# A change to a kernel

A Trainium2 kernel in raw Bass. Each change is traced through the code before it is run; then its result is given, and at the end why.

## The inputs

From the reference program:

~~~python
kernel_name = 'mk_adaln_d2_jaxref_r8_0af8b9'
~~~

The reference program's inputs, by name, type and shape:

~~~text
L0_attn_x: float32 [4, 1024, 128]
L0_attn_qkv_w: float32 [128, 384]
L0_attn_qkv_b: float32 [384]
L0_attn_out_w: float32 [128, 128]
L0_attn_out_b: float32 [128]
L0_attn_proj: float32 [16, 8, 64]
L0_ffn_Wr: float32 [128, 64]
L0_ffn_br: float32 [64]
L0_ffn_Wup: float32 [64, 128, 32]
L0_ffn_bup: float32 [64, 32]
L0_ffn_Wgate: float32 [64, 128, 32]
L0_ffn_bgate: float32 [64, 32]
L0_ffn_Wdown: float32 [64, 32, 128]
L0_ffn_bdown: float32 [64, 128]
L0_c: float32 [4, 128]
L0_wmod: float32 [128, 768]
L1_attn_W_qkv: float32 [384, 128]
L1_attn_W_out: float32 [128, 128]
L1_attn_b_out: float32 [128]
L1_ffn_w_gate: float32 [352, 128]
L1_ffn_w_up: float32 [352, 128]
L1_ffn_w_down: float32 [128, 352]
L1_c: float32 [4, 128]
L1_wmod: float32 [128, 768]
~~~

## The kernel

This version passes the check below. Parts that the changes do not touch are left out, as marked.

~~~python
from contextlib import ExitStack
import concourse.bass as bass
from concourse import mybir
F32 = mybir.dt.float32
F16 = mybir.dt.float16
BF16 = mybir.dt.bfloat16
U32 = mybir.dt.uint32
ALU = mybir.AluOpType
ACT = mybir.ActivationFunctionType
AX = mybir.AxisListType
ds = bass.ds
P = 128
NB = 4
L = 1024
T = NB * L
ST = 512
NC = L // P
WS = 64.0
NH, HD, MF = 16, 8, 64
E, HH = 64, 32
GS, NG = 64, T // 64
BUDGET = NG * 16
EBLK = E * HH // P
# ... lines 24 to 28 left out
QW = 6 * P + I_FF
class Chain:
    def __init__(self, eng, sem, turn=None, per=0, first=0):
        self.eng, self.sem, self.turn, self.per, self.n, self.first = eng, sem, turn, per, 0, first
    def __call__(self, ins):
        self.n += 1
        ins.then_inc(self.sem, 1)
        base = 0 if self.turn is None else self.turn * self.per
        self.eng.wait_ge(self.sem, base + self.first + self.n)
    def end(self):
        assert self.turn is None or self.n == self.per, self.n
# ... lines 40 to 45 left out
def by_block(ap):
    return ap.unsqueeze(2).to_broadcast([P, ap.shape[1], 16])
def fp4_scales(nc, step, src, n, w):
    sc, rc = w["sc"][:, 0:n // 16], w["rc"][:, 0:n // 16]
    mx = w.get("mx", sc)
    step(nc.vector.tensor_reduce(mx, blocks(src), AX.X, ALU.max, apply_absolute_value=True))
    step(nc.vector.scalar_tensor_tensor(sc, mx, 1.0 / 6.0, w["tiny"][:, 0:n // 16], ALU.mult, ALU.max))
    return nc.vector.reciprocal(rc, sc)
def fp4_divide(nc, src, n, w):
    return nc.vector.scalar_tensor_tensor(blocks(w["xn"][:, 0:n]), blocks(src), 1.0 - 2.0 ** -24,
                                          by_block(w["rc"][:, 0:n // 16]), ALU.mult, ALU.mult)
# ... lines 57 to 60 left out
def fp4_grid(nc, step, n, w):
    xn, m = w["xn"][:, 0:n], w["m"][:, 0:n]
    step(nc.vector.tensor_scalar(m.bitcast(U32), xn.bitcast(U32), 0x7F800000, None, ALU.bitwise_and))
    step(nc.vector.tensor_scalar(m, m, 1.0, 1.5 * 2.0 ** 22, ALU.max, ALU.mult))
    return nc.vector.tensor_tensor(xn, xn, m, ALU.add)
GRID_STEPS = 2
STEP = 2.0 ** 22
def fp4_square(nc, dst, xn):
    return nc.scalar.activation(dst, xn, ACT.Square, scale=(STEP / 6.0) ** 0.5)
def fp4_offset(nc, dst, square, least):
    return nc.scalar.activation(dst, square, ACT.Identity, bias=least[:])
def fp4_scale(nc, step, dst, n, w):
    xn = w["xn"][:, 0:n]
    step(nc.vector.tensor_tensor(xn, xn, w["m"][:, 0:n], ALU.subtract))
    return nc.vector.tensor_tensor(blocks(dst), blocks(xn), by_block(w["sc"][:, 0:n // 16]), ALU.mult)
SCALE_STEPS = 1
def fp4_quant(nc, step, src, dst, n, w):
# ... lines 78 to 87 stand in the diff
        def sb(name, shape, dt=F32):
            return ctx.enter_context(nc.sbuf_tensor(name, shape, dt))
        def scoped(stage, kept=()):
            taken = []
            def stand(dma=(), ahead=()):
                engines = (nc.sync, nc.scalar, nc.vector, nc.gpsimd)
                for i, h in enumerate(taken + list(ahead)):
                    engines[i % len(engines)].sem_inc(h, 16 if h in dma else FIRST)
                nc.all_engine_barrier()
# ... lines 97 to 108 left out
        banks = ctx.enter_context(nc.psum_tensor("bank", [P, 8, ST], F32))
        bank = [banks[:, i, :] for i in range(8)]
        XT = sb("XT", [P, T])
        Hhi, Hlo = sb("Hhi", [P, T], F16), sb("Hlo", [P, T], F16)
        ident = sb("ident", [P, P])
        mean_w = sb("mean_w", [P, P])
        centre_w = sb("centre_w", [P, P])
        eps_ln = sb("eps_ln", [P, 1])
        tiny = sb("tiny", [P, ST // P * I_FF // 16])
# ... lines 118 to 130 stand in the diff
        brb = sb("brb", [P, E])
        RS = sb("RS", [P, T // 2])
        keys = sb("keys", [P, T // 2])
        F2f = sb("F2", [P, T // 2])
        F2 = F2f[:].bitcast(F16)
        Wu = [sb(f"Wu{j}", [P, E * HH], F16) for j in "hl"]
        Wg = [sb(f"Wg{j}", [P, E * HH], F16) for j in "hl"]
        Wd = sb("Wd", [P, EBLK, P])
        bu, bg = sb("bu", [P, EBLK]), sb("bg", [P, EBLK])
        bd = [sb(f"bd{j}", [P, P], F16) for j in "hl"]
        spread = sb("spread", [P, EBLK, P], F16)
        ones16 = sb("ones16", [P, P], F16)
        W1 = [sb(f"W1{j}", [P, 3 * P], F16) for j in "hl"]
        Wo1 = sb("Wo1", [P, P])
        wgT, wuT = sb("wgT", [P, I_FF]), sb("wuT", [P, I_FF])
        wdT = sb("wdT", [P, 3, P])
        ahead = ExitStack()
        s_ahead = {n: ctx.enter_context(nc.semaphore("ahead_" + n)) for n in ("wzero", "preset", "wq", "ew", "wg")}
        n_ahead = dict.fromkeys(("wq", "ew", "wg"), 16)
        v1 = ahead.enter_context(nc.sbuf_tensor("v1", [P, 2, 2, 4, NH, 32], F32))
        wq_n, wu_f, wg_f = RS[:, 0:QW], keys[:], F2f[:]
        with ExitStack() as tmp:
            sem, stand = scoped(tmp)
            def tb(name, shape, dt=F32):
# ... lines 155 to 172 stand in the diff
                    eng.wait_ge(s_[name], FIRST + n)
            def cols(u):
                return slice(u * ST, (u + 1) * ST)
            stand(dma=[s_[n] for n in n_load] + s_x + [s_ahead[n] for n in n_ahead], ahead=s_ahead.values())
            with nc.allow_non_contiguous_dma("small transposed weights"), nc.Block() as block:
                @block.sync
                def _(sp):
# ... lines 180 to 198 stand in the diff
                        n_ahead[which] += 16
                    sp.wait_ge(s_x[NU - 1], 32)
                    sp.wait_ge(s_ahead["wzero"], FIRST + 1)
                    for i, w in enumerate((w_gate, w_up)):
# ... lines 203 to 213 stand in the diff
                    step = Chain(pool, s_["const"], first=FIRST)
                    step(nc.gpsimd.memset(ident[:], 1.0))
                    step(nc.gpsimd.affine_select(out=ident[:], in_=ident[:], compare_op=ALU.is_equal, fill=0.0,
# ... lines 217 to 224 stand in the diff
                        tri = causal[P // 2 * half:P // 2 * half + P // 2, :]
                        step(nc.gpsimd.affine_select(out=tri, in_=tri, compare_op=ALU.is_ge, fill=0.0, base=0,
                                                     pattern=[[1, P // 2]], channel_multiplier=-1))
                    step(nc.gpsimd.memset(identb[:], 1.0))
                    step(nc.gpsimd.affine_select(out=identb[:], in_=identb[:], compare_op=ALU.is_equal, fill=0.0,
                                                 base=0, pattern=[[-1, P]], channel_multiplier=1))
                    step(nc.gpsimd.memset(above[:], 0.0))
                    for half in range(2):
                        tri = above[P // 2 * half:P // 2 * half + P // 2, :]
                        step(nc.gpsimd.affine_select(out=tri, in_=tri, compare_op=ALU.is_ge, fill=-3e38, base=0,
# ... lines 235 to 258 stand in the diff
                        upto(act, "xn", u - 3)
# ... lines 260 to 299 stand in the diff
                        upto(pe, "ln", u - 1)
# ... lines 301 to 312 stand in the diff
                                    n = (l * 6 + j) * NB
# ... lines 314 to 371 stand in the diff
        size = 2
        while size <= SORTED_RUN:
            m = size // 2
            SORT_LOCAL.append((size, m > 1))
            while m > 1:
                SORT_LOCAL.append((m, False))
                m //= 2
            size *= 2
        MERGE = [(2 * SORTED_RUN >> i, i == 0) for i in range((2 * SORTED_RUN).bit_length() - 1)]
# ... lines 381 to 390 left out
        def sort_local(dve, a, stepped, base, pads, scores_in, first, last):
            held = HELD if a == 2 else None
            own = slice(a * SORTED_RUN, (a + 1) * SORTED_RUN)
            for i in range(first, last):
# ... lines 395 to 397 left out
                dve.wait_ge(stepped, base + i)
# ... lines 399 to 401 left out
        class Router:
            def __init__(self, tag, tmp, sem):
                def tb(name, shape):
                    return tmp.enter_context(nc.sbuf_tensor(f"{tag}_{name}", shape, F32))
                self.sq, self.xn, self.rs = (tb(n, [P, ST]) for n in ("sq", "xn", "rs"))
                self.hf = self.sq
                self.pr = tb("pr", [P, 4, E])
                self.mx, self.sm, self.rc = (tb(n, [P, 4]) for n in ("mx", "sm", "rc"))
                self.s = {n: sem(f"{tag}_{n}") for n in (
                    "cen", "sq", "xc", "var", "ln", "rs", "xn", "h", "hi", "lo", "r", "lg", "ex", "pr", "t", "td",
# ... lines 412 to 416 left out
            def centre(self, pe, ps, s, u):
                nc.tensor.matmul(ps, centre_w[:], XT[:, s * ST:(s + 1) * ST], start=True,
                                 stop=True).then_inc(self.s["cen"], 1)
            def variance(self, pe, ps, u):
                pe.wait_ge(*self.done(u, "sq"))
                nc.tensor.matmul(ps, mean_w[:], self.sq[:], start=True, stop=True).then_inc(self.s["var"], 1)
            def logits(self, pe, ps, s, u):
                pe.wait_ge(*self.done(u, "lo"))
# ... lines 425 to 434 left out
            def square(self, act, ps, u):
                if u > 0:
                    act.wait_ge(*self.done(u - 1, "lo"))
                act.wait_ge(*self.done(u, "cen"))
                nc.scalar.activation(self.sq[:], ps, ACT.Square).then_inc(self.s["sq"], 1)
            def log_variance(self, act, ps, u):
                if u > 0:
                    act.wait_ge(*self.done(u - 1, "xn"))
                act.wait_ge(*self.done(u, "var"))
                nc.scalar.activation(self.rs[:], ps, ACT.Ln, bias=eps_ln[:]).then_inc(self.s["ln"], 1)
            def inverse_root(self, act, u):
                act.wait_ge(*self.done(u, "ln"))
                nc.scalar.activation(self.rs[:], self.rs[:], ACT.Exp, scale=-0.5).then_inc(self.s["rs"], 1)
            def h_high(self, act, s, u):
                act.wait_ge(*self.done(u, "xn"))
                nc.scalar.activation(Hhi[:, s * ST:(s + 1) * ST], self.xn[:], ACT.Identity,
                                     bias=mod[:, 0, 3, s // 2:s // 2 + 1],
                                     scale=mod[:, 0, 4, s // 2:s // 2 + 1]).then_inc(self.s["hi"], 1)
            def exponent(self, act, u):
                act.wait_ge(*self.done(u, "lg"))
                nc.scalar.activation(self.pr[:], self.pr[:], ACT.Exp).then_inc(self.s["ex"], 1)
            def centred(self, act, ps, u):
                if u > 0:
                    act.wait_ge(*self.done(u - 1, "xn"))
                    act.wait_ge(*self.done(u - 1, "hi"))
                    act.wait_ge(*self.done(u - 1, "h"))
                act.wait_ge(*self.done(u, "cen"))
                nc.scalar.copy(self.xn[:], ps).then_inc(self.s["xc"], 1)
            def take_centred(self, dve, ps, u):
                if u > 0:
                    dve.wait_ge(*self.done(u - 1, "hi"))
                dve.wait_ge(*self.done(u, "sq"))
                nc.vector.tensor_copy(self.xn[:], ps).then_inc(self.s["xc"], 1)
            def normalise(self, dve, u):
                dve.wait_ge(*self.done(u, "xc"))
                dve.wait_ge(*self.done(u, "rs"))
                nc.vector.tensor_tensor(self.xn[:], self.xn[:], self.rs[:], ALU.mult).then_inc(self.s["xn"], 1)
            def modulate(self, eng, s, u, ops=nc.vector):
                b = s // 2
                eng.wait_ge(*self.done(u, "xn"))
                ops.tensor_scalar(self.hf[:], self.xn[:], mod[:, 0, 4, b:b + 1], mod[:, 0, 3, b:b + 1],
                                  ALU.mult, ALU.add).then_inc(self.s["h"], 1)
            def h_low(self, eng, s, u, ops=nc.vector):
                own = slice(s * ST, (s + 1) * ST)
                eng.wait_ge(*self.done(u, "hi"))
                eng.wait_ge(*self.done(u, "h"))
                ops.tensor_tensor(Hlo[:, own], self.hf[:], Hhi[:, own], ALU.subtract).then_inc(self.s["lo"], 1)
            def less_maximum(self, dve, ps, u):
# ... lines 483 to 491 left out
                nc.vector.tensor_tensor(lg[:], lg[:], self.mx[:].unsqueeze(2).to_broadcast([P, 4, E]),
                                        ALU.subtract).then_inc(self.s["lg"], 1)
# ... lines 494 to 504 left out
        def causal_attention():
            NCH, NU, HT = T // P, T // ST, P // 2
            with ExitStack() as tmp:
                sem, stand = scoped(tmp, kept=s_ahead.values())
                def tb(name, shape):
                    return tmp.enter_context(nc.sbuf_tensor("att_" + name, shape, F32))
# ... lines 511 to 518 left out
                cT, yt = tb("cT", [P, ST]), tb("yt", [P, ST])
# ... lines 520 to 534 left out
                n_load = dict.fromkeys(s_load, 16)
# ... lines 536 to 549 left out
                with nc.allow_non_contiguous_dma("small transposed weights"), nc.Block() as block:
                    @block.sync
                    def _(sp):
                        def load(which, dst, src):
                            sp.dma_start(dst, src).then_inc(s_load[which], 16)
                            n_load[which] += 16
# ... lines 556 to 564 left out
                    def _(pool):
# ... lines 566 to 573 left out
                        def residual(s):
                            cols = slice(s * ST, (s + 1) * ST)
# ... lines 576 to 582 left out
                    def _(pe):
# ... lines 584 to 589 left out
                        def project(s, i, ps):
                            cols = slice(s * ST, (s + 1) * ST)
# ... lines 592 to 788 left out
                        pe.wait_ge(*rt.logits_taken(NU - 2))
# ... lines 790 to 793 left out
                    def _(act):
                        def projected(s, i, ps):
# ... lines 796 to 798 left out
                            nc.scalar.activation((q, k)[i][s % 2][:], ps, ACT.Identity, bias=bqk[:, i:i + 1],
                                                 scale=1.0 / WS).then_inc(s_["qke"], 1)
# ... lines 801 to 824 left out
                        def finished(t):
                            act.wait_ge(s_["Y"], FIRST + t // 4)
                            act.wait_ge(s_["C"], FIRST + t + 1)
                            nc.scalar.copy(cT[:, t % 4 * P:(t % 4 + 1) * P], psM[:, 0:P]).then_inc(s_["cd"], 1)
                        def gated(s):
# ... lines 830 to 832 left out
                            nc.scalar.activation(yt[:], psX[0], ACT.Identity, bias=ga_bo[:, 0, s // 2:s // 2 + 1],
                                                 scale=mod[:, 0, 2, s // 2:s // 2 + 1]).then_inc(s_["yd"], 1)
                        def chunk(t):
                            s, ph = t // 4, t % 4
                            masked(t)
                            for r in range(4):
                                if r == 2 and ph == 3 and s > 0:
                                    rt.h_high(act, s - 1, s - 1)
# ... lines 841 to 847 left out
                            if ph in (1, 2) and s + 1 < NU:
                                projected(s + 1, ph - 1, psX[1])
                            outputs(t)
                            if t > 0:
                                finished(t - 1)
                            if ph == 2 and s > 0:
                                rt.log_variance(act, psX[0], s - 1)
                            if t + 1 < NCH:
                                keys_by_token(t + 1)
                            if ph == 2 and s > 0:
# ... lines 858 to 864 stand in the diff
                            features(0, r)
                        keys_by_token(0)
                        for t in range(NCH):
                            chunk(t)
                        finished(NCH - 1)
                        gated(NU - 1)
                    @block.vector
                    def _(dve):
                        def values(s, ps):
                            if s == 0:
                                dve.wait_ge(s_ahead["preset"], FIRST + 3)
# ... lines 876 to 878 left out
                            for j in range(2):
                                rows = slice(HT * j, HT * j + HT)
                                nc.vector.scalar_tensor_tensor(
                                    v1[rows, s % 2, j, :, :, 0:HD].rearrange("p c h e -> p (c h) e"),
                                    ps[rows].rearrange("p (a e) -> p a e", e=HD), 1.0 / WS,
                                    bv[rows].unsqueeze(1).to_broadcast([HT, 4, P]), ALU.mult,
                                    ALU.add).then_inc(s_["vd"], 1)
                        def masked(t):
# ... lines 887 to 889 left out
                            nc.vector.tensor_tensor(am[:, 0], heads,
                                                    causal[:].unsqueeze(1).to_broadcast([P, NH // 2, HT]),
                                                    ALU.mult).then_inc(s_["me"], 1)
                        def state(t, j):
# ... lines 894 to 904 left out
                            else:
                                ins = nc.vector.tensor_tensor(behind[:], before[:], added[j], ALU.add)
                            ins.then_inc(s_[f"Sv{j}"], 1)
                        def divide(t):
# ... lines 909 to 911 left out
                            nc.vector.tensor_scalar(den[:], res[:, :, HD], 1e-6, None, ALU.add).then_inc(s_["den"], 1)
                            dve.wait_ge(s_["den"], FIRST + t + 1)
                            nc.vector.reciprocal(rd[:], den[:]).then_inc(s_["rd"], 1)
# ... lines 915 to 935 left out
                        def weights(t):
# ... lines 937 to 943 left out
                            if t == 1:
# ... lines 945 to 955 left out
                                nc.vector.tensor_copy(gb_tile[:], mod[:, 1, 5, :].unsqueeze(2).to_broadcast(
                                    [P, NB, L // ST])).then_inc(s_["gates"], 1)
                            if t == 2:
                                dve.wait_ge(s_ahead["wq"], n_ahead["wq"])
# ... lines 960 to 970 left out
                            if t == 9:
                                dve.wait_ge(s_ahead["wg"], n_ahead["wg"])
# ... lines 973 to 983 left out
                        def chunk(t):
# ... lines 985 to 999 left out
                            if ph == 3 and s > 0:
                                if s == 1:
                                    dve.wait_ge(s_load["wr"], n_load["wr"])
# ... lines 1003 to 1014 left out
                        dve.wait_ge(s_["yd"], FIRST + NU)
                        nc.vector.tensor_tensor(XT[:, own], XT[:, own], yt[:], ALU.add).then_inc(s_["xu"], 1)
        def experts(sem, ug, at, spare, route_done, beside):
# ... lines 1018 to 1022 left out
            sq, rs, xn, hf = spare
# ... lines 1024 to 1028 left out
            s_D, s_dd, s_rec, s_y, s_x = (sem("ex_" + n) for n in ("D", "dd", "rec", "y", "x"))
            s_cen, s_sq, s_var, s_ln, s_rs, s_xn, s_h, s_hi, s_lo = (
                sem("ex_" + n) for n in ("cen", "sq", "var", "ln", "rs", "xn", "h", "hi", "lo"))
            def upto(eng, s, n):
                if not isinstance(n, int) or n > 0:
                    eng.wait_ge(s, FIRST + n)
# ... lines 1035 to 1041 left out
            def load(sp, t, j, part):
                own, base = parts[j % 2][part], 11 * (j // 2) + 6 * (j % 2)
                sp.dma_start(pg[j % 2][:, own, :], hidden[:, ds(t, 1), base + own.start:base + own.stop, :].rearrange(
                    "p t k c -> p (t k) c")).then_inc(s_pg[j % 2][part], 16)
# ... lines 1046 to 1069 left out
            def on_pe(pe):
                def centre(t):
                    upto(pe, s_x, t + 1)
                    upto(pe, s_xn, t)
                    nc.tensor.matmul(psC[:, :], centre_w[:], XT[:, ds(t * ST, ST)], start=True,
                                     stop=True).then_inc(s_cen, 1)
                def variance(t):
                    upto(pe, s_sq, t + 1)
                    nc.tensor.matmul(psV[:, :], mean_w[:], sq[:], start=True, stop=True).then_inc(s_var, 1)
                def tile(t, j, b, before):
                    cols = ds(t * ST, ST)
# ... lines 1081 to 1111 left out
            def on_act(act):
                def normal(t, b):
# ... lines 1114 to 1121 left out
                    nc.scalar.activation(Hhi[:, ds(t * ST, ST)], xn[:], ACT.Identity,
                                         bias=mod[:, 1, 0, ds(b, 1)],
                                         scale=mod[:, 1, 1, ds(b, 1)]).then_inc(s_hi, 1)
# ... lines 1125 to 1130 left out
            def on_dve(dve):
                def normalise(t, b):
                    upto(dve, s_rs, t + 1)
                    upto(dve, s_hi, t)
                    nc.vector.tensor_tensor(xn[:], psC[:, :], rs[:], ALU.mult).then_inc(s_xn, 1)
                    upto(dve, s_xn, t + 1)
                    upto(dve, s_lo, t)
                    nc.vector.tensor_scalar(hf[:], xn[:], mod[:, 1, 1, ds(b, 1)], mod[:, 1, 0, ds(b, 1)],
                                            ALU.mult, ALU.add).then_inc(s_h, 1)
                def h_low(t):
                    own = ds(t * ST, ST)
                    upto(dve, s_hi, t + 1)
                    upto(dve, s_h, t + 1)
                    nc.vector.tensor_tensor(Hlo[:, own], hf[:], Hhi[:, own], ALU.subtract).then_inc(s_lo, 1)
                def tile(t, j, b, before):
                    cols = ds(t * ST, ST)
                    for k in range(EBLK):
# ... lines 1148 to 1160 left out
                        if k in (2, 4, 6, 8):
                            part = slice((k // 2 - 1) * P, k // 2 * P)
# ... lines 1163 to 1180 left out
        def route():
# ... lines 1182 to 1195 left out
            with ExitStack() as tmp:
                sem, stand = scoped(tmp)
                def tb(name, shape, dt=F32):
                    return tmp.enter_context(nc.sbuf_tensor("so_" + name, shape, dt))
# ... lines 1200 to 1213 left out
                G, lo, pre, gm, chosen = (scr[:, 32 * i:32 * i + n] for i, n in enumerate((32, 1, 32, 32, 32)))
# ... lines 1215 to 1246 left out
                PIECES = ((0, ST), (ST, W))
# ... lines 1248 to 1255 left out
                def scores(dve, i):
                    cols = slice(*PIECES[i])
                    dve.wait_ge(s_le, FIRST + i + 1)
                    nc.vector.tensor_tensor(other[:, cols], other[:, cols], from_v[:, cols], ALU.mult).then_inc(s_fd, 1)
                def low_parts(dve, i):
                    cols = slice(*PIECES[i])
# ... lines 1262 to 1264 left out
                def high_parts(act, i):
                    cols = slice(*PIECES[i])
# ... lines 1267 to 1324 left out
                with nc.allow_low_precision("counts up to 2048, exact in float16"), nc.Block() as block:
                    @block.gpsimd
                    def _(pool):
# ... lines 1328 to 1334 left out
                        for h, o in ((a, z), (z, a)):
                            step(nc.gpsimd.memset(same_half[h, h], 1.0))
                            step(nc.gpsimd.memset(below[h, h], 1.0))
                            step(nc.gpsimd.affine_select(out=below[h, h], in_=below[h, h], compare_op=ALU.is_gt,
                                                         fill=0.0, base=0, pattern=[[1, E]], channel_multiplier=-1))
                            step(nc.gpsimd.memset(swap[h, o], 1.0))
                            step(nc.gpsimd.affine_select(out=swap[h, o], in_=swap[h, o], compare_op=ALU.is_equal,
                                                         fill=0.0, base=0, pattern=[[-1, E]], channel_multiplier=1))
# ... lines 1343 to 1598 left out
        def last_layer(H32):
            EPS = 1e-6
            NT, CH = T // ST, ST // P
            with ExitStack() as tmp:
                sem, stand = scoped(tmp)
                def tb(name, shape):
                    return tmp.enter_context(nc.sbuf_tensor("la_" + name, shape, F32))
# ... lines 1606 to 1619 left out
                def upto(eng, name, n):
                    if n > 0:
                        eng.wait_ge(s_[name], FIRST + n)
# ... lines 1623 to 1631 left out
                def ff(name, shape, dt=F32):
                    return tmp.enter_context(nc.sbuf_tensor("ff_" + name, shape, dt))
# ... lines 1634 to 1659 left out
                with nc.Block() as block:
# ... lines 1661 to 1668 left out
                            nc.gpsimd.tensor_tensor(w["xn"][:], w["xn"][:], mag_x[:], ALU.subtract).then_inc(s_zx, 1)
                            till(pool, s_zx, n + 1)
                            till(pool, s_T2, t)
                            nc.gpsimd.tensor_tensor(blocks(xq[:]), blocks(w["xn"][:]), by_block(w["sc"][:]),
                                                    ALU.mult).then_inc(s_xq, 1)
# ... lines 1674 to 1676 left out
                            nc.gpsimd.tensor_tensor(w["xn"][:], w["xn"][:], mag_h, ALU.subtract).then_inc(s_zh, 1)
                            till(pool, s_zh, t + 1)
                            till(pool, s_T3, t * 3)
                            nc.gpsimd.tensor_tensor(blocks(hq[:]), blocks(w["xn"][:]), by_block(w["sc"][:]),
                                                    ALU.mult).then_inc(s_hq, 1)
# ... lines 1682 to 1686 left out
                    def _(pe):
# ... lines 1688 to 1703 left out
                        def queries(t):
                            upto(pe, "ln", max(0, t - t % 2 - 3 + t % 2))
                            upto(pe, "qd", t)
                            cols = slice(t * ST, (t + 1) * ST)
# ... lines 1708 to 1731 left out
                        def centre(t):
                            upto(pe, "x", t + 1)
                            upto(pe, "xn", t if t < NT - 1 else t - 1)
                            nc.tensor.matmul(centred(t), centre_w[:], XT[:, t * ST:(t + 1) * ST], start=True,
                                             stop=True).then_inc(s_["cen"], 1)
                        def variance(t):
                            upto(pe, "sq", t + 1)
                            upto(pe, "ln", t)
                            upto(pe, "qd", min(NT, t + 4 - t % 2) if t % 2 == 0 else min(NT, t + 4))
                            nc.tensor.matmul(psQ, mean_w[:], squares(t), start=True, stop=True).then_inc(s_["var"], 1)
# ... lines 1742 to 1873 left out
                    def _(act):
# ... lines 1875 to 1883 left out
                        def gated(t):
                            upto(act, "t", t + 1)
                            upto(act, "x", t - 1)
                            nc.scalar.activation(ot[t % 2][:], psT, ACT.Identity, bias=ga_bo[:, 1, t // 2:t // 2 + 1],
                                                 scale=mod[:, 1, 2, t // 2:t // 2 + 1]).then_inc(s_["ot"], 1)
# ... lines 1889 to 1898 left out
                        def modulated(t):
                            b = t // 2
                            upto(act, "xn", t + 1)
                            nc.scalar.activation(H32[:, t * ST:(t + 1) * ST], xn[:], ACT.Identity,
                                                 bias=mod[:, 1, 3, b:b + 1], scale=mod[:, 1, 4, b:b + 1]).then_inc(s_["h"], 1)
# ... lines 1904 to 1935 left out
                        def silu(t, c):
# ... lines 1937 to 2021 left out
                    def _(dve):
                        def keys(g):
                            upto(dve, "v", g + 1)
                            upto(dve, "acc", g - 3)
                            nc.vector.tensor_scalar(kt[g % 4][:], psKV[g % 2].rearrange(
                                "p (i a e) -> p i a e", i=2, a=2)[:, :, 0, :], 0.0, WS * EPS, ALU.max,
                                ALU.add).then_inc(s_["k"], 1)
                        def queries(t):
                            upto(dve, "q", t + 1)
                            nc.vector.tensor_scalar(qT[:, t * ST:(t + 1) * ST], psQ, 0.0, WS * EPS, ALU.max,
                                                    ALU.add).then_inc(s_["qd"], 1)
# ... lines 2033 to 2041 left out
                        def divide(t):
# ... lines 2043 to 2048 left out
                            nc.vector.reciprocal(rd[:], dn[:]).then_inc(s_["rd"], 1)
# ... lines 2050 to 2056 left out
                        def add_x(t):
                            own = slice(t * ST, (t + 1) * ST)
                            upto(dve, "ot", t + 1)
                            nc.vector.tensor_tensor(XT[:, own], XT[:, own], ot[t % 2][:], ALU.add).then_inc(s_["x"], 1)
                        def normalise(t):
                            upto(dve, "rs", t + 1)
                            upto(dve, "h", t)
                            nc.vector.tensor_tensor(xn[:], centred(t), roots(t), ALU.mult).then_inc(s_["xn"], 1)
# ... lines 2065 to 2100 left out
                        def round_x(t):
                            till(dve, s_ax, t - BY_DVE + 1)
                            xn = work_x[t % 2]["xn"][:]
                            nc.vector.tensor_tensor(xn, xn, mag_x[:], ALU.add).then_inc(s_rx, 1)
# ... lines 2105 to 2116 left out
                        def round_hidden(t):
                            till(dve, s_ah, t + 1)
                            xn = work_h[t % 2]["xn"][:]
                            nc.vector.tensor_tensor(xn, xn, mag_h, ALU.add).then_inc(s_round, 1)
# ... lines 2121 to 2123 left out
                            step(nc.vector.tensor_tensor(w["xn"][:], w["xn"][:], mag_h, ALU.subtract))
                            till(dve, s_T3, t * 3)
                            nc.vector.tensor_tensor(blocks(hq[:]), blocks(w["xn"][:]), by_block(w["sc"][:]),
                                                    ALU.mult).then_inc(s_hq, 1)
                        def add_out(t):
# ... lines 2129 to 2131 left out
                            nc.vector.scalar_tensor_tensor(xo[:], psY[:, :], gate[:, t:t + 1], XT[:, t * ST:(t + 1) * ST],
                                                           ALU.mult, ALU.add).then_inc(s_xo, 1)
# ... lines 2134 to 2152 left out
                        def last_turns():
                            p, pp = NB - 1, NB - 2
                            summed(p)
                            normalise(2 * pp)
# ... lines 2157 to 2160 left out
                            normalise(2 * pp + 1)
# ... lines 2162 to 2166 left out
                            normalise(2 * p)
                            normalise(2 * p + 1)
# ... lines 2169 to 2176 left out
                        add_out(NT - 1)
                    @block.sync
                    def _(sp):
                        for t in range(NT):
                            sp.wait_ge(s_e4, FIRST + t + 1)
                            sp.dma_start(out_t[t * CH:(t + 1) * CH].rearrange("c p d -> p c d"), oo[:]).then_inc(s_out, 16)
                        sp.wait_ge(s_out, 16 + NT * 16)
        causal_attention()
        ahead.close()
# ... lines 2186 to 2205 stand in the diff
        dt = _mybir.dt.from_np(_np.dtype(dtype))
        args.append(nc.dram_tensor(f"out_{i}_dram", shape, dt, kind="ExternalOutput").ap())
    program(nc, *args)
    r = _run(nc, [arrays], core_ids=[0])
    return r.results[0]["out_0_dram"]
~~~

## The check

Each version is built for the chip and then run in the instruction-level simulator with its race detector on. The run must end, and the outputs must be finite and agree with the reference within bounds. A version can fail by a data race, a semaphore race, a deadlock, NaN or inf, wrong values, a read of memory that it has not written, or a refusal by the build. The simulator fills memory that was never written with NaN and refuses most reads of bytes that still belong to an earlier tile.

## Change 1, to the kernel above

~~~diff
--- before.py
+++ after.py
@@ -78,10 +78,9 @@
     step(fp4_normalise(nc, step, src, n, w))
     step(fp4_grid(nc, step, n, w))
     return fp4_scale(nc, step, dst, n, w)
-def program(nc, x, qkv_w, qkv_b, out_w, out_b, proj, Wr, br, Wup, bup, Wgate, bgate, Wdown, bdown,
-            c0, wmod0, W_qkv1, W_out1, b_out1, w_gate, w_up, w_down, c1, wmod1, out):
+def program(nc, x, conds, qkv_w, qkv_b, out_w, proj, Wr, br, Wup, bup, Wgate, bgate, Wdown, bdown,
+            wmod0, W_qkv1, W_out1, w_gate, w_up, w_down, wmod1, out):
     hidden = nc.dram_tensor("hidden", (P, T // ST, EBLK // 8 * 11, ST), F32, kind="Internal").ap()
-    x_t = x.rearrange("b (s p) d -> (b s) p d", p=P)
     out_t = out.rearrange("b (s p) d -> (b s) p d", p=P)
     ctx = ExitStack()
     with ctx:
@@ -118,13 +117,14 @@
         mod = sb("mod", [P, 2, 6, NB])
         ga_bo = sb("ga_bo", [P, 2, NB])
         gb_tile = sb("gb_tile", [P, NB, L // ST])
-        bo = sb("bo", [P, 2])
+        cond = sb("cond", [P, 2 * NB + 2])
+        cT, bo = cond[:, 0:2 * NB].rearrange("p (l b) -> p l b", l=2), cond[:, 2 * NB:2 * NB + 2]
         sgn, mag = sb("sgn", [P, 2, NB]), sb("mag", [P, 2, NB])
         Wqkv = [sb(f"Wqkv{j}", [P, 3 * P], F16) for j in "hl"]
         projbd = sb("projbd", [P, NH * MF])
-        bqk = sb("bqk", [P, 2])
+        bqkv = sb("bqkv", [P, 2 + P])
+        bqk, bv = bqkv[:, 0:2], bqkv[:, 2:2 + P]
         identb, above = sb("identb", [P, P], BF16), sb("above", [P, P // 2], BF16)
-        bv = sb("bv", [P, P])
         Wo0 = sb("Wo0", [P, P])
         causal = sb("causal", [P, P // 2])
         Wrs = [sb(f"Wrs{j}", [P, E], F16) for j in "hl"]
@@ -155,18 +155,18 @@
                 return tmp.enter_context(nc.sbuf_tensor("prep_" + name, shape, dt))
             NU = T // ST
             w0 = tb("w0", [P, 3 * P])
-            cT, ce = tb("cT", [P, 2, NB]), tb("ce", [P, 2, NB])
+            ce = tb("ce", [P, 2, NB])
             wm = tb("wm", [P, 2, 6 * P])
-            xin = tb("xin", [P, NU, 4, P])
             sq = [tb(f"sq{i}", [P, ST]) for i in range(2)]
             rs, hf = ([tb(f"{n}{i}", [P, ST]) for i in range(4)] for n in ("rs", "hf"))
             xn = [tb(f"xn{i}", [P, ST]) for i in range(NU)]
-            psT, psMod, cen, var = bank[0:2], bank[2], bank[3:6], bank[6:8]
-            names = ("zero", "const", "mods", "load", "wo", "cw", "ce", "silu", "mod", "dve", "w", "xt", "xtd", "cen", "sq",
+            psMod, cen, var = bank[0], bank[1:6], bank[6:8]
+            N_CEN = len(cen)
+            names = ("const", "cond", "mods", "load", "wo", "cw", "ce", "silu", "mod", "dve", "w", "cen", "sq",
                      "var", "ln", "rs", "xn", "h", "hi", "lo")
             s_ = {n: sem("prep_" + n) for n in names}
             s_x = [sem(f"prep_x{i}") for i in range(NU)]
-            n_load = {"mods": 0, "load": 0, "wo": 0}
+            n_load = {"cond": 0, "mods": 0, "load": 0, "wo": 0}
             N_FIRST, N_CONST = 3, 17
             def upto(eng, name, n):
                 if n > 0:
@@ -180,19 +180,12 @@
                     def load(which, dst, src):
                         sp.dma_start(dst, src).then_inc(s_[which], 16)
                         n_load[which] += 16
-                    load("mods", cT[:, 0, :], c0.rearrange("b k -> k b"))
-                    load("mods", cT[:, 1, :], c1.rearrange("b k -> k b"))
+                    load("cond", cond[:], conds[:, :])
                     load("mods", wm[:, 0, :], wmod0[:, :])
                     load("mods", wm[:, 1, :], wmod1[:, :])
-                    load("mods", bo[:, 0:1], out_b[:].unsqueeze(1))
-                    load("mods", bo[:, 1:2], b_out1[:].unsqueeze(1))
                     load("load", w0[:], qkv_w[:, :])
-                    for i in range(2):
-                        load("load", bqk[:, i:i + 1], qkv_b[P * i:P * (i + 1)].unsqueeze(1))
-                    load("load", bv[:], qkv_b[2 * P:3 * P].partition_broadcast(P))
-                    upto(sp, "zero", 1)
-                    for h in range(NH):
-                        load("load", projbd[HD * h:HD * (h + 1), MF * h:MF * (h + 1)], proj[h])
+                    load("load", bqkv[:], qkv_b[:, :])
+                    load("load", projbd[:], proj[:, :])
                     load("wo", Wo0[:], out_w[:, :])
                     def load_ahead(which, dst, src):
                         sp.dma_start(dst, src).then_inc(s_ahead[which], 16)
@@ -203,11 +196,11 @@
                         for k, n in enumerate(NBLK):
                             load_ahead("wq", wq_n[0:n, (3 * i + k) * P:(3 * i + k + 1) * P], w[P * k:P * k + n, :])
                     load_ahead("wq", wq_n[:, 6 * P:QW], w_down[:, :])
-                    load_ahead("ew", wu_f.rearrange("p (e h) -> p e h", h=HH), Wup.rearrange("e d h -> d e h"))
-                    load_ahead("ew", bg[:], bgate.rearrange("(k a) h -> (a h) k", a=4))
-                    load_ahead("wg", wg_f.rearrange("p (e h) -> p e h", h=HH), Wgate.rearrange("e d h -> d e h"))
-                    load_ahead("wg", Wd[:], Wdown.rearrange("(k a) h d -> (a h) k d", a=4))
-                    load_ahead("wg", bu[:], bup.rearrange("(k a) h -> (a h) k", a=4))
+                    load_ahead("ew", wu_f, Wup[:, :])
+                    load_ahead("ew", bg[:], bgate[:, :])
+                    load_ahead("wg", wg_f, Wgate[:, :])
+                    load_ahead("wg", Wd[:].rearrange("p k d -> p (k d)"), Wdown[:, :])
+                    load_ahead("wg", bu[:], bup[:, :])
                     sp.wait_ge(s_["wo"], 16 + n_load["wo"])
                 @block.gpsimd
                 def _(pool):
@@ -217,8 +210,6 @@
                                                  base=0, pattern=[[-1, P]], channel_multiplier=1))
                     step(nc.gpsimd.memset(mean_w[:], 1.0 / P))
                     assert step.n == N_FIRST
-                    nc.gpsimd.memset(projbd[:], 0.0).then_inc(s_["zero"], 1)
-                    upto(pool, "zero", 1)
                     step(nc.gpsimd.memset(eps_ln[:], LN_EPS))
                     step(nc.gpsimd.memset(causal[:], 1.0))
                     for half in range(2):
@@ -235,24 +226,34 @@
                                                      pattern=[[1, P // 2]], channel_multiplier=-1))
                     step(nc.gpsimd.memset(tiny[:], 1e-12))
                     step(nc.gpsimd.memset(ones16[:], 1.0))
-                    step(nc.gpsimd.memset(spread[:], 1.0))
-                    for part in range(2):
-                        v = spread[E * part:E * part + E, :, :].rearrange("p k (a c) -> p k a c", c=HH)
-                        step(nc.gpsimd.affine_select(out=v, in_=v, compare_op=ALU.is_equal, fill=0.0, base=0,
-                                                     pattern=[[-4, EBLK], [-1, 4], [0, HH]], channel_multiplier=1))
-                    assert step.n == N_CONST
-                    nc.gpsimd.memset(wq_n, 0.0).then_inc(s_ahead["wzero"], 1)
                     step = Chain(pool, s_ahead["preset"], first=FIRST)
                     step(nc.gpsimd.memset(v1[:], 0.0))
                     for j in range(2):
                         rows = slice(P // 2 * j, P // 2 * j + P // 2)
                         step(nc.gpsimd.memset(v1[rows, :, j, :, :, HD:HD + 1], 1.0))
+                    nc.gpsimd.memset(wq_n, 0.0).then_inc(s_ahead["wzero"], 1)
+                    def h_full(u):
+                        b = u // 2
+                        upto(pool, "dve", 4)
+                        upto(pool, "xn", u + 1)
+                        upto(pool, "lo", u - 3)
+                        nc.gpsimd.tensor_scalar(hf[u % 4][:], xn[u][:], mod[:, 0, 1, b:b + 1], mod[:, 0, 0, b:b + 1],
+                                                ALU.mult, ALU.add).then_inc(s_["h"], 1)
+                    for u in range(NU):
+                        h_full(u)
+                    nc.gpsimd.memset(spread[:], 1.0).then_inc(s_["const"], 1)
+                    upto(pool, "const", N_CONST - 2)
+                    for part in range(2):
+                        v = spread[E * part:E * part + E, :, :].rearrange("p k (a c) -> p k a c", c=HH)
+                        nc.gpsimd.affine_select(out=v, in_=v, compare_op=ALU.is_equal, fill=0.0, base=0,
+                                                pattern=[[-4, EBLK], [-1, 4], [0, HH]],
+                                                channel_multiplier=1).then_inc(s_["const"], 1)
                 @block.scalar
                 def _(act):
                     def square(u):
                         upto(act, "cen", u + 1)
                         upto(act, "var", u - 1)
-                        nc.scalar.activation(sq[u % 2][:], cen[u % 3], ACT.Square).then_inc(s_["sq"], 1)
+                        nc.scalar.activation(sq[u % 2][:], cen[u % N_CEN], ACT.Square).then_inc(s_["sq"], 1)
                     def inverse_root(u):
                         upto(act, "const", N_FIRST + 1)
                         upto(act, "var", u + 1)
@@ -260,40 +261,24 @@
                         nc.scalar.activation(rs[u % 4][:], var[u % 2], ACT.Ln, bias=eps_ln[:]).then_inc(s_["ln"], 1)
                         upto(act, "ln", u + 1)
                         nc.scalar.activation(rs[u % 4][:], rs[u % 4][:], ACT.Exp, scale=-0.5).then_inc(s_["rs"], 1)
-                    def h_high(u):
-                        b = u // 2
-                        upto(act, "xn", u + 1)
-                        upto(act, "dve", 2)
-                        nc.scalar.activation(Hhi[:, cols(u)], xn[u][:], ACT.Identity, bias=mod[:, 0, 0, b:b + 1],
-                                             scale=mod[:, 0, 1, b:b + 1]).then_inc(s_["hi"], 1)
+                    for u in range(NU):
+                        act.dma_start(XT[:, cols(u)], x[:, cols(u)]).then_inc(s_x[u], 16)
                     nc.scalar.preload_act_table_set("natural_log_exp_and_others")
-                    for i in range(NU):
-                        act.dma_start(xin[:, i], x_t[4 * i:4 * i + 4].rearrange("s p d -> p s d")).then_inc(s_x[i], 16)
                     for u in range(NU):
                         square(u)
+                        if u == 0:
+                            act.wait_ge(s_["cond"], 16 + n_load["cond"])
+                            nc.scalar.activation(ce[:], cT, ACT.Exp, scale=-1.0).then_inc(s_["ce"], 1)
                         if u > 0:
                             inverse_root(u - 1)
-                        if u == 2:
-                            act.wait_ge(s_["mods"], 16 + n_load["mods"])
-                            nc.scalar.activation(ce[:], cT[:], ACT.Exp, scale=-1.0).then_inc(s_["ce"], 1)
-                        if u > 3:
-                            h_high(u - 4)
                     inverse_root(NU - 1)
-                    for u in range(NU - 4, NU):
-                        h_high(u)
                 @block.tensor
                 def _(pe):
-                    def columns(u):
+                    def centre(u):
                         pe.wait_ge(s_x[u], 32)
-                        upto(pe, "xtd", u - 1)
-                        for c in range(4):
-                            t = nc.tensor.transpose(psT[u % 2][:, c * P:(c + 1) * P], xin[:, u, c, :], ident[:])
-                        t.then_inc(s_["xt"], 1)
-                    def centre(u):
                         upto(pe, "cw", 1)
-                        upto(pe, "xtd", u + 1)
-                        upto(pe, "xn", u - 2)
-                        nc.tensor.matmul(cen[u % 3], centre_w[:], XT[:, cols(u)], start=True,
+                        upto(pe, "xn", u - N_CEN + 1)
+                        nc.tensor.matmul(cen[u % N_CEN], centre_w[:], XT[:, cols(u)], start=True,
                                          stop=True).then_inc(s_["cen"], 1)
                     def variance(u):
                         upto(pe, "sq", u + 1)
@@ -301,12 +286,11 @@
                         nc.tensor.matmul(var[u % 2], mean_w[:], sq[u % 2][:], start=True, stop=True).then_inc(s_["var"], 1)
                     upto(pe, "const", N_FIRST)
                     for u in range(NU):
-                        columns(u)
+                        centre(u)
                         if u > 0:
-                            centre(u - 1)
-                        if u > 1:
-                            variance(u - 2)
-                        if u == 5:
+                            variance(u - 1)
+                        if u == 4:
+                            pe.wait_ge(s_["mods"], 16 + n_load["mods"])
                             upto(pe, "silu", 1)
                             for l in range(2):
                                 for j in range(6):
@@ -314,58 +298,48 @@
                                     m = nc.tensor.matmul(psMod[:, n:n + NB], wm[:, l, j * P:(j + 1) * P], cT[:, l, :],
                                                          start=True, stop=True)
                             m.then_inc(s_["mod"], 1)
-                    centre(NU - 1)
-                    variance(NU - 2)
                     variance(NU - 1)
                 @block.vector
                 def _(dve):
                     step = Chain(dve, s_["dve"], first=FIRST)
-                    def columns(u):
-                        upto(dve, "xt", u + 1)
-                        nc.vector.tensor_copy(XT[:, cols(u)], psT[u % 2]).then_inc(s_["xtd"], 1)
                     def normalise(u):
                         upto(dve, "rs", u + 1)
-                        nc.vector.tensor_tensor(xn[u][:], cen[u % 3], rs[u % 4][:], ALU.mult).then_inc(s_["xn"], 1)
-                    def h_full(u):
+                        nc.vector.tensor_tensor(xn[u][:], cen[u % N_CEN], rs[u % 4][:], ALU.mult).then_inc(s_["xn"], 1)
+                    def h_high(u):
                         b = u // 2
                         upto(dve, "xn", u + 1)
-                        upto(dve, "lo", u - 3)
-                        nc.vector.tensor_scalar(hf[u % 4][:], xn[u][:], mod[:, 0, 1, b:b + 1], mod[:, 0, 0, b:b + 1],
-                                                ALU.mult, ALU.add).then_inc(s_["h"], 1)
+                        nc.vector.tensor_scalar(Hhi[:, cols(u)], xn[u][:], mod[:, 0, 1, b:b + 1], mod[:, 0, 0, b:b + 1],
+                                                ALU.mult, ALU.add).then_inc(s_["hi"], 1)
                     def h_low(u):
                         upto(dve, "hi", u + 1)
                         upto(dve, "h", u + 1)
                         nc.vector.tensor_tensor(Hlo[:, cols(u)], hf[u % 4][:], Hhi[:, cols(u)],
                                                 ALU.subtract).then_inc(s_["lo"], 1)
-                    columns(0)
                     upto(dve, "const", N_FIRST)
                     nc.vector.tensor_tensor(centre_w[:], ident[:], mean_w[:], ALU.subtract).then_inc(s_["cw"], 1)
-                    for u in range(1, NU):
-                        columns(u)
-                        if u == 6:
+                    upto(dve, "ce", 1)
+                    nc.vector.tensor_scalar(ce[:], ce[:], 1.0, None, ALU.add).then_inc(s_["w"], 1)
+                    upto(dve, "w", 1)
+                    nc.vector.reciprocal(ce[:], ce[:]).then_inc(s_["w"], 1)
+                    upto(dve, "w", 2)
+                    nc.vector.tensor_tensor(cT, cT, ce[:], ALU.mult).then_inc(s_["silu"], 1)
+                    for u in range(NU):
+                        normalise(u)
+                        if u == 2:
+                            dve.wait_ge(s_["load"], 16 + n_load["load"])
+                            step(nc.vector.tensor_scalar(Wqkv[0][:], w0[:], WS, None, ALU.mult))
+                            step(nc.vector.scalar_tensor_tensor(Wqkv[1][:], w0[:], WS, Wqkv[0][:], ALU.mult,
+                                                                ALU.subtract))
+                        if u == 3:
                             upto(dve, "mod", 1)
                             step(nc.vector.tensor_copy(mod[:].rearrange("p l j b -> p (l j b)"), psMod[:, 0:12 * NB]))
                             step(nc.vector.tensor_scalar(mod[:, :, 1, :], mod[:, :, 1, :], 1.0, None, ALU.add))
-                        if u > 2:
-                            normalise(u - 3)
-                        if u == 4:
-                            upto(dve, "ce", 1)
-                            nc.vector.tensor_scalar(ce[:], ce[:], 1.0, None, ALU.add).then_inc(s_["w"], 1)
-                            upto(dve, "w", 1)
-                            nc.vector.reciprocal(ce[:], ce[:]).then_inc(s_["w"], 1)
-                            upto(dve, "w", 2)
-                            nc.vector.tensor_tensor(cT[:], cT[:], ce[:], ALU.mult).then_inc(s_["silu"], 1)
-                    dve.wait_ge(s_["load"], 16 + n_load["load"])
-                    step(nc.vector.tensor_scalar(Wqkv[0][:], w0[:], WS, None, ALU.mult))
-                    step(nc.vector.scalar_tensor_tensor(Wqkv[1][:], w0[:], WS, Wqkv[0][:], ALU.mult, ALU.subtract))
-                    for u in range(3):
-                        h_full(u)
-                        h_low(u)
-                        normalise(u + 5)
-                    for u in range(3, NU):
-                        h_full(u)
                         if u > 3:
-                            h_low(u - 1)
+                            h_high(2 * u - 8)
+                            h_high(2 * u - 7)
+                            if u > 4:
+                                h_low(2 * u - 9)
+                            h_low(2 * u - 8)
                     h_low(NU - 1)
         SORTED_RUN = L // 2
         SORT_LOCAL = []
@@ -858,7 +832,6 @@
                                 rt.inverse_root(act, s - 1)
                             if ph == 3 and s > 0:
                                 rt.exponent(act, s - 1)
-                        nc.scalar.preload_act_table_set("natural_log_exp_and_others")
                         for i in range(2):
                             projected(0, i, psX[i])
                         for r in range(4):
@@ -2186,20 +2159,37 @@
         route()
         H32 = sb("H32", [P, T])
         last_layer(H32)
-_INS = ['L0_attn_x', 'L0_attn_qkv_w', 'L0_attn_qkv_b', 'L0_attn_out_w', 'L0_attn_out_b', 'L0_attn_proj',
+_INS = ['L0_attn_x', 'conds', 'L0_attn_qkv_w', 'L0_attn_qkv_b', 'L0_attn_out_w', 'L0_attn_proj',
         'L0_ffn_Wr', 'L0_ffn_br', 'L0_ffn_Wup', 'L0_ffn_bup', 'L0_ffn_Wgate', 'L0_ffn_bgate', 'L0_ffn_Wdown',
-        'L0_ffn_bdown', 'L0_c', 'L0_wmod', 'L1_attn_W_qkv', 'L1_attn_W_out', 'L1_attn_b_out', 'L1_ffn_w_gate',
-        'L1_ffn_w_up', 'L1_ffn_w_down', 'L1_c', 'L1_wmod']
+        'L0_ffn_bdown', 'L0_wmod', 'L1_attn_W_qkv', 'L1_attn_W_out', 'L1_ffn_w_gate', 'L1_ffn_w_up', 'L1_ffn_w_down',
+        'L1_wmod']
 _OUTS = [((NB, L, P), 'float32')]
 def kernel(**inputs):
     import numpy as _np
     import concourse.bacc as _bacc
     from concourse import mybir as _mybir
     from concourse.bass_utils import run_bass_kernel_spmd as _run
+    def by_feature(w):
+        return w.transpose(1, 0, 2).reshape(w.shape[1], -1)
+    laid = {name: _np.asarray(a) for name, a in inputs.items()}
+    laid["conds"] = _np.concatenate([laid["L0_c"].T, laid["L1_c"].T, laid["L0_attn_out_b"][:, None],
+                                     laid["L1_attn_b_out"][:, None]], axis=1)
+    laid["L0_attn_x"] = laid["L0_attn_x"].reshape(-1, P).T
+    b = laid["L0_attn_qkv_b"]
+    laid["L0_attn_qkv_b"] = _np.concatenate([b[0:2 * P].reshape(2, P).T, _np.broadcast_to(b[2 * P:], (P, P))], axis=1)
+    proj = _np.zeros((NH, HD, NH, MF), _np.float32)
+    for h in range(NH):
+        proj[h, :, h] = laid["L0_attn_proj"][h]
+    laid["L0_attn_proj"] = proj.reshape(P, NH * MF)
+    for name in ("L0_ffn_Wup", "L0_ffn_Wgate"):
+        laid[name] = by_feature(laid[name])
+    laid["L0_ffn_Wdown"] = by_feature(laid["L0_ffn_Wdown"].reshape(EBLK, P, P))
+    for name in ("L0_ffn_bup", "L0_ffn_bgate"):
+        laid[name] = laid[name].reshape(EBLK, P).T
     nc = _bacc.Bacc("TRN2", target_bir_lowering=False, num_devices=1)
     arrays, args = {}, []
     for name in _INS:
-        a = _np.ascontiguousarray(inputs[name])
+        a = _np.ascontiguousarray(laid[name])
         arrays[f"in_{name}_dram"] = a
         args.append(nc.dram_tensor(f"in_{name}_dram", a.shape, _mybir.dt.from_np(a.dtype), kind="ExternalInput").ap())
     for i, (shape, dtype) in enumerate(_OUTS):
~~~

### Trace

1. The hunks, in order.
- Signature: `conds` replaces `out_b`, `b_out1`, `c0`, `c1`; `x_t` goes.
- Buffers: `cond` [P,10] holds `cT` and `bo`; `bqkv` [P,130] holds `bqk` and `bv`; `xin` and the old `cT` go.
- PSUM: `psMod` is bank 0, `cen` banks 1-5, `var` banks 6-7.
- Semaphores: `zero`, `xt`, `xtd` go and `cond` comes.
- Sync: the loads become plain 2-D copies.
- Pool: `projbd` is no longer cleared, `wq_n` is cleared later, `h_full` arrives, `spread` moves last.
- Scalar: it loads `XT` directly, computes `ce` after `square(0)`, and loses `h_high`.
- Tensor: the transposes go; the mod matmuls run at `u == 4`.
- Vector: SiLU first, weights at 2, mod at 3, `h_high` from 4.
- Attention: one table preload is removed.
- Host: the arrays are laid out and `_INS` is reordered.

2. Do the arguments still line up? `_INS` gives x, conds, qkv_w, qkv_b, out_w, proj, Wr, br, Wup, bup, Wgate, bgate, Wdown, bdown, wmod0, W_qkv1, W_out1, w_gate, w_up, w_down, wmod1. That is 21 names in the order of `program`, then `out`. Other uses of the removed names, if any, would be in left-out lines.

3. Are the host layouts right?
- `conds` joins [128,4], [128,4], [128,1], [128,1], which is [128,10]. `"p (l b) -> p l b"` with l=2 gives layer 0 in columns 0-3 and layer 1 in 4-7. `bo` is columns 8-9.
- `x.reshape(-1, P).T` is [128,4096], token b*1024+s, the old order.
- The bias is [128,2] beside a broadcast [128,128], so 130 columns.
- `proj[h, :, h]` is [8,64], and row 8h+d, column 64h+m matches the old block loads. The zeros now come from the host, so dropping the memset leaves no unwritten bytes in `projbd`.
- `by_feature` of Wup gives [128, 64*32=2048], the old `d e h`, and `keys` is 2048 wide.
- Wdown as (16,128,128), transposed, gives row (a h), then k, d. The biases reshape to (16,128).T, equal to `(a h) k`. All agree.

4. Are the new views usable where handles stood? `bv[rows].unsqueeze(1)` indexes an access pattern, as `ps[rows]` does beside it. `bqk[:, i:i + 1]` and `cT[:, l, :]` are ordinary slices. Attention's own `cT` is a local name under `att_cT`. The left-out uses of `bo` cannot be seen. Permanent SBUF grows by about 32 bytes before padding, while the stage loses 16 KiB of `xin`.

5. Are the DMA thresholds right? `stand` presets every name in `n_load` to 16. One cond load gives 32, and scalar waits `16 + n_load["cond"]` = 32. `mods` now has two loads and tensor waits 48. `load` has three (w0, bqkv, projbd) and vector waits 64. Each multi-DMA wait here takes the full total; by the Trainium skill's DMA page an intermediate value does not tell which bytes have landed. `s_x[u]` goes 16 to 32, and tensor waits 32 before `centre(u)` reads `XT`. In prep `XT` is no longer written by vector, so `xtd` has no remaining waiter among the changed lines.

6. Can startup lock up? Vector first waits const 3 and writes `centre_w` (`cw` 1), and only then waits `ce`. Tensor does `centre(0)` after `s_x[0]` and `cw`. Scalar does `square(0)`, then waits cond and writes `ce`. Vector then adds, takes the reciprocal and multiplies, with `w` 1 and `w` 2 awaited between, and raises `silu`. Its in-place write of `cT` follows scalar's read through `ce`. No cycle exists.

7. Can the mod step lock up? Vector at u=3 runs `normalise(3)`, needing rs 4. Scalar gives that with `inverse_root(3)` after `square(4)`, which needs cen 5 and var 3. Tensor at u=4 issues `centre(4)` (4-5+1=0, no wait) and `variance(3)` (sq 4, ln 2) before it waits mods and silu. So rs 4 does not depend on the mod matmuls. Vector then waits mod 1, which needs only silu and mods. While vector is held, xn is 4. Closed.

8. Does the five-bank ring hold? `centre(5)` rewrites bank 1 after xn 1, `centre(7)` rewrites bank 3 after xn 3. `normalise(u)` follows rs, var and sq of the same u, so scalar's read is finished too and two engines never share the bank. `var[u % 2]` is reused after ln u-1. The `psMod` outputs occupy 48 columns of bank 0, each a complete `start=True` product, and vector copies after `mod`. Clearing written-bits there harms no open group.

9. Could Pool read `mod` half-finished? Vector's chain makes four steps: two weight steps at u=2, then copy and plus-one at u=3. `upto(pool, "dve", 4)` covers all four. `h_full` touches only SBUF, so Pool's lack of a PSUM path does not matter. `hf[4 % 4]` waits lo 1, `hf[7 % 4]` waits lo 4.

10. Do `h_high` and `h_low` run in order? At u=4: high 0,1 and low 0. At u=5: high 2,3 and low 1,2. At u=6: high 4,5 and low 3,4. At u=7: high 6,7 and low 5,6, then low 7. Each index occurs once. `h_low(4)` needs h 5, so Pool needs xn 5 and lo 1, both earlier. `h_low(7)` needs h 8, so lo 4, earlier. `h_high(7)` follows `normalise(7)`. Vector reads `mod` after its chain's wait. No cycle, and hi minus h still uses the same mult-add on the same operands.

11. Do Pool's counts hold? Consts: 3, then eps 4, causal 5-7, identb 8-9, above 10-12, tiny 13, ones16 14. The spread memset makes 15, and `N_CONST - 2` = 15 is awaited before the selects. The two selects cover partitions 0-63 and 64-127, so they are disjoint; nobody in the block reads `spread`. Could a later reader outrun them? Later stages start through the block end and `nc.all_engine_barrier()`, just as `Hlo` from the last `h_low` is handed over. The preset chain still makes 3, matching `FIRST + 3`.

12. Is `wq_n` loaded before its clear? Sync waits `s_x[NU - 1]` at 32 and wzero at `FIRST + 1` first. Pool raises wzero before any `h_full` wait, so the later place cannot block sync.

13. Does the lost preload give wrong activations? Prep preloads the same set. The Trainium skill's ScalarE page says the back end puts a load before every activation that needs one, so at worst a load is repeated.

14. Weighing: every wait has a reachable increment and every layout matches. The riskiest new access is Pool's `h_full` reading `mod` and `xn[u]` while vector works; `upto(pool, "dve", 4)` and `upto(pool, "xn", u + 1)` close it. What stays open is only left-out uses of `bo` and the removed names. The forecast is a pass.

Verdict before the run: it passes the check (chance of passing: 88 in 100).

### Result

The version passed the check. It also gave the right result on a Trainium2 chip.

## Why change 1 passed

A near version failed with a data race:

~~~text
RaceCondition: Single-core race (core 0)
WRITE(prep_hf1) without proper synchronization with prior op READ(prep_hf1) which is DVE instruction #21, but this WRITE is only synchronized with DVE instructions through #20.
Prior Instruction I-384 : DVE TensorTensor wait:S[prep_h]>=3 out=[dt.float16@Hlo_set+512:[[4096, 128], [1, 512]]] in=[dt.float32@prep_hf1_set:[[512, 128], [1, 512]], dt.float16@Hhi_set+512:[[4096, 128], [1, 512]]] op=AluOpType.subtract  update:S[prep_lo]++1
[cut]
~~~

From that version to this one:

~~~diff
--- before.py
+++ after.py
@@ -168,5 +168,5 @@
             s_x = [sem(f"prep_x{i}") for i in range(NU)]
             n_load = {"cond": 0, "mods": 0, "load": 0, "wo": 0}
-            N_FIRST, N_CONST = 3, 15
+            N_FIRST, N_CONST = 3, 17
             def upto(eng, name, n):
                 if n > 0:
@@ -338,7 +338,7 @@
                             h_high(2 * u - 8)
                             h_high(2 * u - 7)
-                            h_low(2 * u - 8)
                             if u > 4:
                                 h_low(2 * u - 9)
+                            h_low(2 * u - 8)
                     h_low(NU - 1)
         SORTED_RUN = L // 2
~~~

The riskiest spot is Pool's four-slot `hf` ring. `h_full(5)` rewrites `hf[1]`, which `h_low(1)` must already have read. Pool waits only on a count, `upto(pool, "lo", u - 3)`, which is lo 2 for u = 5. A count of 2 means `h_low(0)` and `h_low(1)` only if Vector issues `h_low` in index order.

The passing loop does so: 0 at u = 4, then `h_low(2 * u - 9)` before `h_low(2 * u - 8)`, giving 1,2 then 3,4 then 5,6, and finally 7.

The near version put `h_low(2 * u - 8)` first, giving 0,2,1. Its second increment came from `h_low(2)`, so `h_full(5)` could write `prep_hf1` while `h_low(1)` was still to read it. The message matches: the prior read I-384 writes `Hlo_set+512`, block 1, and waits `S[prep_h]>=3`, which is `FIRST` plus 2 with `FIRST` = 1. It is DVE #21, while the write is synchronized only through #20, the `h_low` issued before it.

The deciding rule comes from the code: a counting wait names a particular reader only if increments come in the order the waiter assumes. The message confirms the missing order. The other differing line, `N_CONST`, is not the reported fault: it does not touch `hf`. With 15 there, `upto(pool, "const", N_CONST - 2)` would have asked only for 13, while the `spread` memset is const step 15, so 17 is needed for the selects to wait for that memset.

The trace in hindsight. The forecast was right. Steps 9 and 10 decide it together: step 9 gives the lo thresholds and step 10 lists the `h_low` order 0, 1,2, 3,4, 5,6, 7. Neither says that the thresholds depend on that order, and step 14 names the reads of `mod` and `xn[u]` as riskiest, closed by the dve and xn waits rather than by the lo wait. The real risk is therefore only partly argued.

Step 10 is false in "hi minus h": the code computes `hf` minus `Hhi`. The other counts agree with the code.

Steps 2, 4 and 14 left uses of `bo` and removed names in left-out lines open; the pass settles these.

To carry over. When a ring slot is released by a count of completed reads and the reads come from a reordered or skewed loop, write out the order in which the increments are issued and check that count n means reads 0 to n-1.
